# A change to a kernel

A Trainium2 kernel in raw Bass for eight cores. Each change is traced through the code before it is run; then its result is given, and at the end why.

## The inputs

The reference program's inputs, by name, type and shape, before any split over the cores:

~~~text
L0_attn_T: float32 [4, 4096, 1024]
L0_attn_norm_scale: float32 [1024]
L0_attn_in_w: float32 [2048, 1024]
L0_attn_in_b: float32 [2048]
L0_attn_dw_w: float32 [1024, 1, 3]
L0_attn_dw_b: float32 [1024]
L0_attn_pw_w: float32 [1024, 1024]
L0_attn_pw_b: float32 [1024]
L0_attn_f_win: float32 [64, 1024]
L0_attn_f_wout: float32 [1024, 64]
L0_attn_f_logA: float32 [64]
L0_attn_f_B: float32 [64]
L0_attn_f_C: float32 [64]
L0_attn_f_logdt: float32 []
L0_attn_b_win: float32 [64, 1024]
L0_attn_b_wout: float32 [1024, 64]
L0_attn_b_logA: float32 [64]
L0_attn_b_B: float32 [64]
L0_attn_b_C: float32 [64]
L0_attn_b_logdt: float32 []
L0_attn_out_w: float32 [1024, 1024]
L0_attn_out_b: float32 [1024]
L0_ffn_w1: float32 [1024, 4096]
L0_ffn_b1: float32 [4096]
L0_ffn_w2: float32 [4096, 1024]
L0_ffn_b2: float32 [1024]
~~~

## The kernel

This version passes the check below. Parts that the changes do not touch are left out, as marked.

~~~python
import itertools
import numpy as np
from contextlib import ExitStack
import concourse.bass as bass
import concourse.mybir as mybir
from concourse.bass_utils import run_bass_kernel_spmd
F32 = mybir.dt.float32
AF = mybir.ActivationFunctionType
ALU = mybir.AluOpType
NT, NOUT = 2114, 2048
D, DC, HC = 1024, 8, 32
GROUPS = [(0, 530), (530, 1058), (1058, 1586), (1586, 2114), (1536, 2048), (1024, 1536), (512, 1024), (0, 512)]
NQ, NP = 8, 4
GW, HW = 530, 265
CH = 4
LNS = [("ln1", 0), ("ln1", 1), ("ln2", 0), ("ln1", 2), ("ln2", 1), ("ln1", 3), ("ln2", 2), ("ln2", 3),
       ("ln3", 4), ("ln3", 5), ("ln3", 6), ("ln3", 7)]
Z_SLOTS = (6, 7, 8, 9, 10, 13, 14, 15)
WOUT_SLOTS = (9, 10, 13, 15)
ENDED = ((0, 1, 4, 5), (2, 3, 6, 7))
SB1, SB2, SINB, SINX, SPWB, SOUTB, SDW, SDWB, SNS = 0, 32, 40, 48, 56, 64, 72, 96, 104
SLOGA, SBP, SCP, SLOGDT = 112, 113, 114, 115
SPRM, SPBZ, SRC, SCON = 116, 136, 152, 168
NS = 172
COL_ABAR, COL_BBAR = SPRM + 3, SPRM + 15
O_XB = [0, DC * GW]
O_TN = 2 * DC * GW
O_LNX = O_TN + DC * (GW + 2)
O_LNT = O_LNX + DC * GW
O_H = O_LNT + 16 * HW
O_HT = O_H + DC * GW
O_W = O_HT + 16 * HW
WS = 7 * 512
O_SIDE = O_W + 4 * WS
O_DATA = O_SIDE + 2 * 1024
O_LN = O_DATA + NT + 2
O_GT = O_LN + 5 * GW
POOL_W = O_GT + 2 * GW
P_PW, P_INX, P_WOC = O_H, O_XB[1], O_GT
P_VT, P_WJ, P_WIN, P_WT = O_W + 2 * WS, O_W + 3 * WS, O_SIDE, O_SIDE + 1024
A11, A12, A21, A22, S1, S2, S4 = (512 * i for i in range(7))
S3 = A21
PRODUCTS = {1: (A11, ("b", 0, 0)), 6: (S2, ("t", 1)), 5: (S1, ("t", 0)), 7: (S3, ("t", 2)),
            2: (A12, ("b", 1, 0)), 4: (A22, ("t", 3)), 3: (S4, ("b", 1, 1))}
ORDER = (1, 6, 5, 2, 7, 3, 4)
BANK = {1: 0, 2: 0, 6: 2, 7: 2, 4: 2, 5: 4, 3: 4}
def half(q):
    return (GROUPS[q][1] - GROUPS[q][0]) // 2
def zhalf(g):
    return (min(GROUPS[g][1], NOUT) - GROUPS[g][0]) // 2
def ln2_in(q):
    return LNS.index(("ln2", q - 1)) if 0 < q < NP else None
def ln_next(q):
    return None if q in (NP - 1, NQ - 1) else LNS.index(("ln1" if q < NP else "ln3", q + 1))
def after_slot(q, t):
    i, j = ln2_in(q), ln_next(q)
    if i is not None and t == 1:
        yield ("mean", i)
    if i is not None and t == 2:
        yield ("msq", i)
    if 0 < q < NP and t == 5:
        yield ("v", q - 1)
# ... lines 63 to 68 left out
    if j is not None and t == 11:
        yield ("mean", j)
    if j is not None and t == 12:
        yield ("msq", j)
def between_passes():
    g, q = NP - 1, NP
    for m in range(DC):
        yield ("z", g - 1, m)
        if m == 2:
            yield ("mean", LNS.index(("ln2", g)))
        if m == 3:
            yield ("msq", LNS.index(("ln2", g)))
    yield ("v", g)
    for m in range(DC):
        yield ("z", g, m)
    for of in ((q, 0), (q, 1), (q, 2), (q + 1, 0), (q + 1, 1), (q + 1, 2), (q, 3), (q + 1, 3)):
        yield ("wout",) + of
    for m in range(DC):
        yield ("ow", q, m)
    for m in range(DC):
        yield ("ow", q + 1, m)
        if m == 1:
            yield ("mean", LNS.index(("ln3", q)))
        if m == 2:
            yield ("msq", LNS.index(("ln3", q)))
def build_nc():
    nc = bass.Bass("TRN2", target_bir_lowering=False)
    dram = lambda n, s, k: nc.dram_tensor(n, s, F32, kind=k).ap()
    ap_in = dram("T_fm", [D, NT], "ExternalInput")
    ap_smalls = dram("smalls", [128, NS], "ExternalInput")
    ap_w1 = dram("w1s", [CH, 4, 128, 2048], "ExternalInput")
    ap_w2 = dram("w2s", [CH, 4, 128, 2048], "ExternalInput")
    ap_wz = dram("wz_r", [DC, 128, 1024], "ExternalInput")
    ap_ow = dram("ow_r", [DC, 128, 1024], "ExternalInput")
    ap_inx = dram("in_wx", [D, D], "ExternalInput")
    ap_pw = dram("pw_w", [D, D], "ExternalInput")
    ap_win = dram("win_cat", [D, 128], "ExternalInput")
    ap_woc = dram("wout_cat", [128, D], "ExternalInput")
    ap_out = dram("out_fm", [D, NOUT], "ExternalOutput")
    ap_xsc = dram("x_sc", [D, NOUT], "Internal")
    ap_gsc = dram("gate_sc", [DC, 128, NOUT], "Internal")
    ap_vsc = dram("vt_sc", [3, 128, 1024], "Internal")
    ap_csc = dram("woc_sc", [128, 1024], "Internal")
    ap_wsc = dram("w_sc", [16, 2, 128, WS], "Internal")
    with ExitStack() as es:
        pool = es.enter_context(nc.sbuf_tensor("pool", [128, POOL_W], F32))
        SM = es.enter_context(nc.sbuf_tensor("smalls_s", [128, NS], F32))
        ONESD = es.enter_context(nc.sbuf_tensor("ones_d", [128, 128], F32))
        PS = es.enter_context(nc.psum_tensor("ps", [128, 8, 512], F32))
        sem = lambda n: es.enter_context(nc.semaphore(n))
        small_in, win_in, inx_in, ones = sem("small_in"), sem("win_in"), sem("inx_in"), sem("ones")
        pw_in = [sem("pw_in%d" % k) for k in range(DC)]
        x_in = [sem("x_in0"), sem("x_in1")]
        w_in, combined = [sem("w_in%d" % i) for i in range(4)], sem("combined")
        w_out = [sem("w_out%d" % i) for i in range(4)]
        side_in = [sem("side_in0"), sem("side_in1")]
        prm_a, prm_v = sem("prm_a"), sem("prm_v")
        fold_mm, fold_ev, vt_ev, con_ev = sem("fold_mm"), sem("fold_ev"), sem("vt_ev"), sem("con_ev")
        vt_out, woc_in, woc_ok, woc_out = sem("vt_out"), sem("woc_in"), sem("woc_ok"), sem("woc_out")
        up_mm, up_cp, up_ev, gelu, ht_ok = sem("up_mm"), sem("up_cp"), sem("up_ev"), sem("gelu"), sem("ht_ok")
        doubled, down_mm, down_ev = sem("doubled"), sem("down_mm"), sem("down_ev")
        vtap_mm, aux_mm = sem("vtap_mm"), sem("aux_mm")
        squared, sq_sum = sem("squared"), sem("sq_sum")
        mean_cp, var_ev, var_rec, root, v_ev = sem("mean_cp"), sem("var_ev"), sem("var_rec"), sem("root"), sem("v_ev")
        lnx_ok, lnt_ok, tn_ok, x2_ok = sem("lnx_ok"), sem("lnt_ok"), sem("tn_ok"), sem("x2_ok")
        gate_ok, gate_out = sem("gate_ok"), [sem("gate_out0"), sem("gate_out1")]
        gate_in, yg = [sem("gate_in%d" % i) for i in range(8)], sem("yg")
        scanned, x3_ok, x_out, halved, out_done = sem("scanned"), sem("x3_ok"), sem("x_out"), sem("halved"), sem("out_done")
        block = es.enter_context(nc.Block())
        def pv(off, w):
            return pool[:, off:off + w]
        def sc(col, n=1):
            return SM[:, col:col + n]
        def xk(q, k, n=None):
            return pv(O_XB[q % 2] + k * GW, 2 * half(q) if n is None else n)
        def tiles(off, first, n, h, w):
            a = pool[:, off + first * GW:off + (first + n) * GW].rearrange("p (k t) -> p k t", k=n)
            return a[:, :, h * w:(h + 1) * w]
        def combos(off, j, first, n, w):
            o = off + (4 * j + first) * HW
            return pool[:, o:o + n * HW].rearrange("p (k t) -> p k t", k=n)[:, :, :w]
        def moving(off_b, off_t, operand, k, n):
            if operand[0] == "b":
                return pv(off_b + (4 * operand[1] + k) * GW + operand[2] * n, n)
            return pv(off_t + (4 * operand[1] + k) * HW, n)
        def tn_place(g):
            return O_H if g == NP - 1 else O_TN
        def tn(g, k, a, w):
            return pv(tn_place(g) + k * (GW + 2) + 2 + a, w)
        def yg_place(q):
            return O_H + DC * (GW + 2) if q == NP + 1 else O_TN
        def gates_place(q, m):
            return {NP: O_LNX, NP + 1: O_LNT}[q] + 1024 * m if q < NP + 2 else O_GT
        def lnb(j, w):
            return pv(O_LN + j * GW, w)
        def pair(b, n):
            return PS[:, b:b + 2, :n]
        def two(ap):
            return ap.rearrange("p (h n) -> p h n", h=2)
        def gt(s, w):
            return pv(O_GT + (s % 2) * GW, w)
        order = [("mean", 0), ("msq", 0)]
        aux_bank, aux_before = {("mean", 0): 6, ("msq", 0): 4}, {("mean", 0): None, ("msq", 0): None}
        held = {6: ("mean", 0)}
        for q in range(NQ):
            for t in range(16):
# ... lines 175 to 193 left out
        def side_user_done(e, block):
            kind, q, m = block
            if kind == "vt":
                e.wait_ge(vtap_mm, 3 * q + m + 1)
            elif kind == "woc":
                e.wait_ge(aux_mm, aux_count["wout", NP + 1 if q == NP else q, 3])
            else:
                e.wait_ge(aux_mm, aux_count[block])
        def read_out(e, what):
            kind, *of = what
            if kind == "main":
                e.wait_ge(down_ev, 9 * (8 * NP - 1) + {0: 6, 2: 9, 4: 8}[of[0]])
            elif kind == "mean":
                e.wait_ge(mean_cp, of[0] + 1)
            elif kind == "msq":
                e.wait_ge(var_ev, of[0] + 1)
            elif kind == "v":
# ... lines 211 to 217 left out
        def aux_done(e, *what):
            e.wait_ge(aux_mm, aux_count[what])
        @block.sync
        def _(e):
            side_of = {b: n for n, b in enumerate(side_blocks)}
            def load(q, src):
                a, b = GROUPS[q]
                to = pv(O_XB[q % 2], DC * GW).rearrange("p (k t) -> p k t", k=DC)[:, :, :b - a]
                e.dma_start(out=to, in_=src[:, a:b].rearrange("(k p) t -> p k t", p=128)).then_inc(x_in[q % 2], 16)
            def load_pair(q, t):
                c, s = t // 4, 16 * q + t
                src = ap_w1 if t % 4 < 2 else ap_w2
                if s >= 2:
                    u, v = divmod(s - 2, 4)
                    if v < 2:
                        e.wait_ge(up_mm, 7 * (2 * u + v + 1))
                    else:
                        e.wait_ge(down_mm, 7 * (2 * u + v - 1))
                for p in range(2):
                    n = 2 * (s % 2) + p
                    if q == 0:
                        if s >= 2:
                            e.wait_ge(w_out[n], 16 * (s // 2))
                        e.dma_start(out=pv(O_W + n * WS, 2048), in_=src[c, 2 * (t % 2) + p]).then_inc(w_in[n], 16)
                    else:
                        if s < 18:
                            e.wait_ge(w_out[n], 16 * 8)
                        e.dma_start(out=pv(O_W + n * WS, WS), in_=ap_wsc[t, p]).then_inc(w_in[n], 16)
            def load_side(kind, q, m):
                n = side_of[kind, q, m]
                if n >= 2:
                    side_user_done(e, side_blocks[n - 2])
                src = ap_csc if kind == "woc" else {"vt": ap_vsc, "z": ap_wz, "ow": ap_ow}[kind][m]
                e.dma_start(out=pv(O_SIDE + (n % 2) * 1024, 1024), in_=src).then_inc(side_in[n % 2], 16)
            def store_x2(g):
                a, w = GROUPS[g][0], 2 * zhalf(g)
                for k in range(DC):
                    e.wait_ge(x2_ok, DC * g + k + 1)
                    e.dma_start(out=ap_xsc[k * 128:(k + 1) * 128, a:a + w], in_=xk(g, k, w)).then_inc(x_out, 16)
            def store_out(q):
                a, b = GROUPS[q]
                for n, m in enumerate(ENDED[0] + ENDED[1]):
                    e.wait_ge(halved, DC * (q - NP) + n + 1)
                    e.dma_start(out=ap_out[m * 128:(m + 1) * 128, a:b], in_=xk(q, m)).then_inc(out_done, 16)
            e.dma_start(out=sc(0, NS), in_=ap_smalls).then_inc(small_in, 16)
            e.dma_start(out=pv(P_WIN, 1024).rearrange("p (k n) -> p k n", k=DC),
                        in_=ap_win.rearrange("(k p) n -> p k n", p=128)).then_inc(win_in, 16)
            for k in range(DC):
                e.dma_start(out=pv(P_PW + k * 1024, 1024), in_=ap_pw[k * 128:(k + 1) * 128, :]).then_inc(pw_in[k], 16)
            load(0, ap_in)
            for k in range(DC):
                e.dma_start(out=pv(P_INX + k * 1024, 1024), in_=ap_inx[k * 128:(k + 1) * 128, :]).then_inc(inx_in, 16)
            load_pair(0, 0)
            e.wait_ge(woc_ok, 1)
            e.dma_start(out=ap_csc, in_=pv(P_WOC, 1024)).then_inc(woc_out, 16)
            e.wait_ge(vt_ev, DC)
            for j in range(3):
                e.dma_start(out=ap_vsc[j].rearrange("p (k n) -> p k n", k=DC),
                            in_=pv(P_VT, 3072).rearrange("p (k j n) -> p k j n", k=DC, j=3)[:, :, j, :]).then_inc(vt_out, 16)
            e.wait_ge(vt_out, 48)
            e.wait_ge(woc_out, 16)
            e.wait_ge(con_ev, 1)
            load_pair(0, 1)
            load(1, ap_in)
            for q in range(NQ):
                for t in range(16):
                    if q % NP or t >= 2:
                        load_pair(q, t)
                    if t == 2 and q > NP:
                        store_out(q - 1)
                        if q + 1 < NQ:
                            e.wait_ge(out_done, 16 * DC * (q - NP))
                            load(q + 1, ap_xsc)
                    if t == 6 and 0 < q < NP:
                        load_side("vt", q - 1, 2)
                    if t == 8 and 0 < q < NP:
                        store_x2(q - 1)
                        if q + 1 < NP:
                            e.wait_ge(x_out, 16 * DC * q)
                            load(q + 1, ap_in)
                    for what in after_slot(q, t):
# ... lines 299 to 343 left out
        def _(e):
            next_side = itertools.count()
            def side():
                n = next(next_side)
                e.wait_ge(side_in[n % 2], 16 * (n // 2 + 1))
                return O_SIDE + (n % 2) * 1024
            def stat(what, i):
                n, b = half(LNS[i][1]), aux_bank[what, i]
                e.wait_ge(sq_sum, DC * (i + 1))
                src = lnb(0 if what == "mean" else 1, 2 * n)
                e.matmul(PS[:, b, :n], ONESD[:, :], src[:, :n], start=True, stop=True)
                e.matmul(PS[:, b + 1, :n], ONESD[:, :], src[:, n:], start=True, stop=True).then_inc(aux_mm, 1)
            def v_tile(g):
                b, n = aux_bank["v", g], half(g)
                e.wait_ge(tn_ok, DC * (g + 1))
                for j in range(3):
                    w = side()
                    for h in range(2):
                        for k in range(DC):
                            mm = e.matmul(PS[:, b + h, :n], pv(w + k * 128, 128), tn(g, k, h * n - 2 + j, n),
                                          start=j + k == 0, stop=j == 2 and k == DC - 1)
                    mm.then_inc(vtap_mm, 1)
            def z_tile(g, m):
                w, b, n = side(), aux_bank["z", g, m], zhalf(g)
                e.wait_ge(tn_ok, DC * (g + 1))
                for h in range(2):
                    for k in range(DC):
                        mm = e.matmul(PS[:, b + h, :n], pv(w + k * 128, 128), tn(g, k, h * n, n),
                                      start=k == 0, stop=k == DC - 1)
                mm.then_inc(aux_mm, 1)
            woc = {}
            def wout_tile(q, m):
                b, n, of = aux_bank["wout", q, m], 2 * half(q), max(q, NP + 1)
                if of not in woc:
                    woc[of] = side()
                e.wait_ge(scanned, 2)
                for h in range(2):
                    mm = e.matmul(PS[:, b + h, :n], pv(woc[of] + (2 * m + h) * 128, 128),
                                  pv(O_DATA + 1 + GROUPS[q][0], n), start=True, stop=True)
                mm.then_inc(aux_mm, 1)
            def ow_tile(q, m):
                w, b, n = side(), aux_bank["ow", q, m], 2 * half(q)
                e.wait_ge(yg, max(yg_count[q, j] for j in range(4)))
                for k in range(DC):
                    mm = e.matmul(PS[:, b, :n], pv(w + k * 128, 128), pv(yg_place(q) + k * 512, n),
                                  start=k == 0, stop=k == DC - 1)
                mm.then_inc(aux_mm, 1)
            def aux(what):
                if aux_before[what]:
                    read_out(e, aux_before[what])
                kind, *of = what
                if kind in ("mean", "msq"):
                    stat(kind, *of)
                else:
                    {"v": v_tile, "z": z_tile, "wout": wout_tile, "ow": ow_tile}[kind](*of)
            def product(p, s, n, off_b, off_t, done):
                which, operand = PRODUCTS[p]
                for i in range(2):
                    for k in range(4):
                        mm = e.matmul(PS[:, BANK[p] + i, :n], pv(O_W + (2 * (s % 2) + i) * WS + which + k * 128, 128),
                                      moving(off_b, off_t, operand, k, n), start=p in (1, 6, 5) and k == 0,
                                      stop=k == 3, skip_group_check=True)
                mm.then_inc(done, 1)
            def banks_free(p, q, t):
                up, r = t % 4 < 2, t % 4
                u = 8 * q + 2 * (t // 4) + r % 2
                if p in (7, 2, 4, 3):
                    if up and p == 2:
                        e.wait_ge(up_cp, u + 1)
                    elif up:
                        e.wait_ge(up_ev, 5 * u + {7: 1, 3: 2, 4: 3}[p])
                    else:
                        e.wait_ge(down_ev, 9 * u + {2: 3, 7: 4, 3: 5, 4: 7}[p])
                elif q == 0 and t == 0:
                    e.wait_ge(*{1: (vt_ev, 6), 6: (vt_ev, 8), 5: (con_ev, 1)}[p])
                elif q == NP and t == 0:
                    read_out(e, main_after[BANK[p]])
                elif r in (1, 2):
                    v = u - 1 if r == 1 else u + 1
                    if p == 1:
                        e.wait_ge(gelu, 8 * v + 2)
                    else:
                        e.wait_ge(up_ev, 5 * v + {6: 5, 5: 4}[p])
                else:
                    e.wait_ge(down_ev, 9 * (u - 1) + {1: 6, 6: 9, 5: 8}[p])
            e.wait_ge(ones, 1)
            e.wait_ge(win_in, 16)
            for k in range(DC):
                e.wait_ge(pw_in[k], 16)
                for d in range(DC):
                    mm = e.matmul(PS[:, d, :128], pv(P_PW + k * 1024 + d * 128, 128), pv(P_WIN + k * 128, 128),
                                  start=k == 0, stop=k == DC - 1, skip_group_check=True)
            mm.then_inc(fold_mm, 1)
            e.wait_ge(fold_ev, DC)
            aux(("mean", 0))
            aux(("msq", 0))
            e.wait_ge(inx_in, 16 * DC)
            for d in range(DC):
                if d >= 4:
                    e.wait_ge(vt_ev, d - 3)
                for k in range(DC):
                    mm = e.matmul(PS[:, d % 4, :384], pv(P_INX + k * 1024 + d * 128, 128), pv(P_WJ + k * 384, 384),
                                  start=k == 0, stop=k == DC - 1)
                mm.then_inc(fold_mm, 1)
            e.wait_ge(var_ev, 1)
            e.wait_ge(prm_v, 3)
            for k in range(DC):
                e.matmul(PS[:, 5, :2], pv(P_WT + k * 128, 128), sc(SRC + 2 * k, 2), start=k == 0, stop=False)
            for k in range(DC):
                mm = e.matmul(PS[:, 5, :2], pv(P_WIN + k * 128, 128), sc(SPBZ + 2 * k, 2), start=False, stop=k == DC - 1)
            mm.then_inc(fold_mm, 1)
            for q in range(NQ):
                n = half(q)
                for t in range(16):
                    s, r, up = 16 * q + t, t % 4, t % 4 < 2
                    u = 8 * q + 2 * (t // 4)
                    off_b, off_t, done = (O_LNX, O_LNT, up_mm) if up else (O_H, O_HT, down_mm)
                    e.wait_ge(w_in[2 * (s % 2)], 16 * (s // 2 + 1))
                    e.wait_ge(w_in[2 * (s % 2) + 1], 16 * (s // 2 + 1))
                    for p in ORDER:
                        if r == 2:
                            if p in (1, 2, 3):
                                e.wait_ge(gelu, 8 * u + 8 + {1: 2, 3: 4, 2: 8}[p])
                            else:
                                e.wait_ge(ht_ok, 4 * u + 4 + {5: 1, 6: 2, 7: 3, 4: 4}[p])
                        elif t == 0 and p == 1:
                            e.wait_ge(lnx_ok, DC * (q + 1))
                        elif t == 0 and p == 6:
                            e.wait_ge(lnt_ok, 8 * (q + 1))
                        if p == 6:
                            e.wait_ge(combined, min(2 * s, 30) + 2)
                        banks_free(p, q, t)
                        product(p, s, n, off_b, off_t, done)
                    for what in after_slot(q, t):
                        aux(what)
                if q == NP - 1:
                    for what in between_passes():
                        aux(what)
        @block.scalar
        def _(e):
            def act(out, in_, func, **kw):
                e.drain()
                return e.activation(out=out, in_=in_, func=func, **kw)
            def squares(i, ks):
                name, q = LNS[i]
                for k in ks:
                    n = DC * i + k
                    if k == 0:
                        if i and LNS[i - 1][0] == "ln2":
                            e.wait_ge(x2_ok, DC * (LNS[i - 1][1] + 1))
                        elif i:
                            e.wait_ge(var_ev, i)
                        if name == "ln1":
                            e.wait_ge(x_in[q % 2], 16 * (q // 2 + 1))
                        elif name == "ln2":
                            e.wait_ge(down_ev, 72 * (q + 1))
                    if k >= 2:
                        e.wait_ge(sq_sum, n - 1)
                    if name == "ln3":
                        e.wait_ge(x3_ok, DC * (q - NP) + k + 1)
                    act(lnb(2 + k % 2, 2 * half(q)), xk(q, k), AF.Square,
                        scale=0.5 if name == "ln2" else 1.0).then_inc(squared, 1)
            def mean_out(i):
                n, s = half(LNS[i][1]), 0.5 if LNS[i][0] == "ln2" else 1.0
                aux_done(e, "mean", i)
                b = aux_bank["mean", i]
                act(two(lnb(4, 2 * n)), pair(b, n), AF.Copy, scale=s)
                act(two(lnb(2, 2 * n)), pair(b, n), AF.Square, scale=s).then_inc(mean_cp, 1)
            roots_before = [sum(2 if n == "ln2" else 1 for n, _ in LNS[:i]) for i in range(len(LNS))]
            def root1(i):
                w = 2 * half(LNS[i][1])
                e.wait_ge(var_rec, roots_before[i] + 1)
                act(lnb(1, w), lnb(1, w), AF.Sqrt).then_inc(root, 1)
            def root2(i):
                w = 2 * half(LNS[i][1])
                e.wait_ge(var_rec, roots_before[i] + 2)
                act(lnb(2, w), lnb(0, w), AF.Sqrt).then_inc(root, 1)
            def gate(g, m):
                n, s = zhalf(g), DC * g + m
                aux_done(e, "z", g, m)
                if s >= 2:
                    e.wait_ge(gate_out[s % 2], 16 * (s // 2))
                else:
                    e.wait_ge(woc_out, 16)
                act(two(gt(s, 2 * n)), pair(aux_bank["z", g, m], n), AF.Sigmoid, bias=sc(SINB + m)).then_inc(gate_ok, 1)
                e.wait_ge(gate_ok, s + 1)
                a = GROUPS[g][0]
                e.dma_start(out=ap_gsc[m, :, a:a + 2 * n], in_=gt(s, 2 * n)).then_inc(gate_out[s % 2], 16)
            def gates_stored(s):
                e.wait_ge(gate_out[0], 16 * (s // 2))
                e.wait_ge(gate_out[1], 16 * (s // 2))
            def load_gates(q, m):
                a, b = GROUPS[q]
                if q >= NP + 2 and yg_count[q, m] > 9:
                    e.wait_ge(yg, yg_count[q, m] - 1)
                e.dma_start(out=pv(gates_place(q, m), 1024).rearrange("p (m t) -> p m t", m=2),
                            in_=ap_gsc[2 * m:2 * m + 2, :, a:b].rearrange("m p t -> p m t")).then_inc(gate_in[4 * (q % 2) + m], 16)
            def halve(q, r):
                e.wait_ge(down_ev, 9 * (8 * q + 7 + r))
                for m in ENDED[r]:
                    act(xk(q, m), xk(q, m), AF.Copy, scale=0.5).then_inc(halved, 1)
            P = SPRM
            e.dma_start(out=pv(P_WOC, 1024), in_=ap_woc).then_inc(woc_in, 16)
            e.wait_ge(small_in, 16)
            act(sc(P + 0), sc(SLOGDT), AF.Exp)
            act(sc(P + 1), sc(SLOGA), AF.Exp).then_inc(prm_a, 1)
            e.wait_ge(prm_v, 1)
            act(sc(P + 3), sc(P + 2), AF.Exp, scale=-1.0).then_inc(prm_a, 1)
            squares(0, range(DC))
            mean_out(0)
            for d in range(DC):
                e.wait_ge(fold_mm, d + 2)
                act(pv(P_VT + d * 384, 384), PS[:, d % 4, :384], AF.Copy).then_inc(vt_ev, 1)
                if d == 0:
                    root1(0)
            for q in range(NQ):
                n = half(q)
                i, j = ln2_in(q), ln_next(q)
                for t in range(16):
                    c, r = t // 4, t % 4
                    for what in (after_slot(q, t - 1) if t else after_slot(q - 1, 15) if q else ()):
                        if what[0] == "z":
                            gate(*what[1:])
                        elif what[0] == "mean":
                            mean_out(what[1])
                    if t == 0 and q > NP:
                        halve(q - 1, 1)
                    if t == 0 and i is not None:
                        squares(i, (0, 1))
                    if r < 2:
                        u = 8 * q + 2 * c + r
                        f = 2 * r
                        e.wait_ge(up_mm, 7 * u + 1)
                        act(tiles(O_H, 4 + f, 2, 0, n), pair(0, n), AF.Copy).then_inc(up_cp, 1)
                        if t == 0 and i is not None:
                            squares(i, (2, 3, 4, 5, 6))
                        if t == 13 and j is not None:
                            root1(j)
                        e.wait_ge(up_mm, 7 * u + 4)
                        for p in range(2):
                            act(pv(O_H + (f + p) * GW, n), PS[:, p, :n], AF.Gelu, bias=sc(SB1 + 8 * c + f + p)).then_inc(gelu, 1)
                        for m, h, ready in ((4, 1, 3), (0, 1, 4), (4, 0, 5)):
                            e.wait_ge(up_ev, 5 * u + ready)
                            for p in range(2):
                                of = pv(O_H + (m + f + p) * GW + h * n, n)
                                act(of, of, AF.Gelu, bias=sc(SB1 + 8 * c + m + f + p)).then_inc(gelu, 1)
                    if t == 0:
                        if i is not None:
                            squares(i, (7,))
                        e.wait_ge(lnx_ok, DC * (q + 1))
                        for k in range(DC):
                            act(xk(q, k), xk(q, k), AF.Identity, scale=2.0, bias=sc(SB2 + k)).then_inc(doubled, 1)
                    if t == 3 and i is not None:
                        root1(i)
# ... lines 598 to 604 left out
                if q == NP - 1:
                    i = LNS.index(("ln2", q))
                    squares(i, range(DC))
                    for m in range(3):
                        gate(q - 1, m)
                    mean_out(i)
                    gate(q - 1, 3)
                    root1(i)
# ... lines 613 to 626 left out
                    squares(i, range(DC))
                    mean_out(i)
                    root1(i)
            halve(NQ - 1, 1)
        @block.vector
        def _(e):
            def tt(out, a, b, op):
                e.drain()
                return e.tensor_tensor(out=out, in0=a, in1=b, op=op)
            def ts(out, a, s1, s2, op0, op1):
                e.drain()
                return e.tensor_scalar(out=out, in0=a, scalar1=s1, scalar2=s2, op0=op0, op1=op1)
            def stt(out, a, s, b, op0, op1):
                e.drain()
                return e.scalar_tensor_tensor(out=out, in0=a, scalar=s, in1=b, op0=op0, op1=op1)
            def recip(out, a):
                e.drain()
                return e.reciprocal(out=out, in_=a)
            def sums(i, ks):
                name, q = LNS[i]
                w = 2 * half(q)
                if name == "ln1" and ks[0] == 0:
                    e.wait_ge(x_in[q % 2], 16 * (q // 2 + 1))
                for k in ks:
                    if k == 1:
                        tt(lnb(0, w), xk(q, 0), xk(q, 1), ALU.add)
                    elif k > 1:
                        tt(lnb(0, w), lnb(0, w), xk(q, k), ALU.add)
                    e.wait_ge(squared, DC * i + k + 1)
                    s = lnb(2 + k % 2, w)
                    if k == 0:
                        ts(lnb(1, w), s, 1.0, 0.0, ALU.mult, ALU.add).then_inc(sq_sum, 1)
                    else:
                        tt(lnb(1, w), lnb(1, w), s, ALU.add).then_inc(sq_sum, 1)
            roots_before = [sum(2 if n == "ln2" else 1 for n, _ in LNS[:i]) for i in range(len(LNS))]
            def variance(i):
                n = half(LNS[i][1])
                w = 2 * n
                aux_done(e, "msq", i)
                e.wait_ge(mean_cp, i + 1)
                tt(two(lnb(0, w)), pair(aux_bank["msq", i], n), two(lnb(2, w)), ALU.subtract).then_inc(var_ev, 1)
                if LNS[i][0] != "ln2":
                    ts(lnb(0, w), lnb(0, w), 1e-5, 0.0, ALU.add, ALU.add)
                    recip(lnb(1, w), lnb(0, w)).then_inc(var_rec, 1)
                else:
                    ts(lnb(3, w), lnb(0, w), 1e-5, 0.0, ALU.add, ALU.add)
                    recip(lnb(1, w), lnb(3, w))
                    tt(lnb(2, w), lnb(0, w), lnb(1, w), ALU.mult).then_inc(var_rec, 1)
            def second_factor(i):
                w = 2 * half(LNS[i][1])
                ts(lnb(3, w), lnb(2, w), 1e-6, 0.0, ALU.add, ALU.add)
                recip(lnb(0, w), lnb(3, w)).then_inc(var_rec, 1)
            def normalize(i, ks):
                q = LNS[i][1]
                w = 2 * half(q)
                if ks[0] == 0:
                    e.wait_ge(root, roots_before[i] + 1)
                    if q:
                        e.wait_ge(up_mm, 56 * q)
                for k in ks:
                    to = pv(O_LNX + k * GW, w)
                    tt(to, xk(q, k), lnb(4, w), ALU.subtract)
                    tt(to, to, lnb(1, w), ALU.mult).then_inc(lnx_ok, 1)
            def combine3(off_b, off_t, f, n, done):
                b = lambda k, h: tiles(off_b, 4 * k + f, 2, h, n)
                t = lambda j: combos(off_t, j, f, 2, n)
                tt(t(0), b(0, 1), b(0, 0), ALU.subtract).then_inc(done, 1)
                tt(t(1), b(1, 1), t(0), ALU.subtract).then_inc(done, 1)
                tt(t(2), b(1, 1), b(0, 1), ALU.subtract).then_inc(done, 1)
            def combine1(off_b, off_t, f, n, done):
                tt(combos(off_t, 3, f, 2, n), tiles(off_b, 4 + f, 2, 0, n), combos(off_t, 1, f, 2, n),
                   ALU.subtract).then_inc(done, 1)
            def combine(off_b, off_t, f, n, done):
                combine3(off_b, off_t, f, n, done)
                combine1(off_b, off_t, f, n, done)
            def normalize2(i, ks):
                g = LNS[i][1]
                w = 2 * half(g)
                if ks[0] == 0:
                    e.wait_ge(root, roots_before[i] + 2)
                    tt(lnb(3, w), lnb(1, w), lnb(2, w), ALU.mult)
                    new = pv(tn_place(g), DC * (GW + 2)).rearrange("p (k t) -> p k t", k=DC)
                    if g == 0:
# ... lines 710 to 718 left out
                for k in ks:
                    t = lnb(0 if k % 2 else 2, w)
                    stt(t, xk(g, k), 0.5, lnb(4, w), ALU.mult, ALU.subtract)
                    stt(tn(g, k, 0, w), t, sc(SNS + k), lnb(3, w), ALU.mult, ALU.mult).then_inc(tn_ok, 1)
            def residual2(i, ks):
                g = LNS[i][1]
                w = 2 * half(g)
                if ks[0] == 0:
                    ts(lnb(0, w), lnb(1, w), 0.5, 0.5, ALU.mult, ALU.add)
                    tt(lnb(2, w), lnb(4, w), lnb(1, w), ALU.mult)
                for k in ks:
                    tt(xk(g, k), xk(g, k), lnb(0, w), ALU.mult)
                    tt(xk(g, k), xk(g, k), lnb(2, w), ALU.subtract).then_inc(x2_ok, 1)
            def v_out(g):
                a, n = GROUPS[g][0], half(g)
                e.wait_ge(vtap_mm, 3 * g + 3)
                to = pv(O_DATA + a, 2 * n)
                ts(two(to), pair(aux_bank["v", g], n), sc(SCON), sc(COL_BBAR), ALU.add, ALU.mult).then_inc(v_ev, 1)
                if g == 0:
                    tt(pv(O_DATA + 1, 1), pv(O_DATA + 1, 1), sc(SCON + 3), ALU.subtract)
                lo, hi = O_DATA + max(a, 1), O_DATA + min(a + 2 * n, NOUT + 1)
                e.drain()
                scan = e.tensor_tensor_scan(out=pool[0:64, lo:hi], data0=SM[0:64, COL_ABAR:COL_ABAR + 1].broadcast_to([64, hi - lo]),
                                     data1=pool[0:64, lo:hi], initial=0.0 if g == 0 else pool[0:64, lo - 1:lo],
                                     op0=ALU.mult, op1=ALU.add)
                if g == NP - 1:
                    scan.then_inc(scanned, 1)
            def scan_back():
                lo, hi = O_DATA + 1, O_DATA + NT
                e.drain()
                e.tensor_tensor_scan(out=pool[64:128, hi - 1:lo - 1:-1],
                                     data0=SM[64:128, COL_ABAR:COL_ABAR + 1].broadcast_to([64, hi - lo]),
                                     data1=pool[64:128, hi - 1:lo - 1:-1], initial=0.0,
                                     op0=ALU.mult, op1=ALU.add).then_inc(scanned, 1)
            def gated(q, m):
                aux_done(e, "wout", q, m)
                e.wait_ge(gate_in[4 * (q % 2) + m], 16 * (q // 2 - 1))
                tt(two(pv(yg_place(q) + m * 1024, 1024)), pair(aux_bank["wout", q, m], 512),
                   two(pv(gates_place(q, m), 1024)), ALU.mult).then_inc(yg, 1)
            def attended(q, m):
                if m == 0:
                    e.wait_ge(x_in[q % 2], 16 * (q // 2 + 1))
                aux_done(e, "ow", q, m)
                stt(xk(q, m), PS[:, aux_bank["ow", q, m], :2 * half(q)], sc(SOUTB + m), xk(q, m),
                    ALU.add, ALU.add).then_inc(x3_ok, 1)
            def between_a(q, t, i, j):
# ... lines 765 to 821 left out
                    if t == 6:
                        residual2(i, (3, 4))
                if j is not None:
                    if t == 10:
                        sums(j, (5, 6, 7))
                    if t == 12:
                        variance(j)
                    if t == 13:
                        normalize(j, (0,))
                    if t == 14:
                        normalize(j, (2, 6))
            P = SPRM
            e.wait_ge(small_in, 16)
            e.wait_ge(prm_a, 1)
            tt(sc(P + 2), sc(P + 1), sc(P + 0), ALU.mult).then_inc(prm_v, 1)
            e.wait_ge(prm_a, 2)
            ts(sc(P + 5), sc(P + 1), 1e-6, 0.0, ALU.is_lt, ALU.add)
            ts(sc(P + 6), sc(P + 1), -1.0, 0.0, ALU.mult, ALU.add)
            ts(sc(P + 7), sc(P + 5), -1.0, 1.0, ALU.mult, ALU.add)
            ts(sc(P + 4), sc(P + 3), 1.0, -1.0, ALU.mult, ALU.add)
            tt(sc(P + 8), sc(P + 6), sc(P + 7), ALU.mult)
            tt(sc(P + 9), sc(P + 8), sc(P + 5), ALU.add)
            recip(sc(P + 10), sc(P + 9))
            tt(sc(P + 11), sc(P + 4), sc(P + 10), ALU.mult)
            tt(sc(P + 12), sc(P + 5), sc(P + 0), ALU.mult)
            tt(sc(P + 13), sc(P + 11), sc(P + 7), ALU.mult)
            tt(sc(P + 14), sc(P + 13), sc(P + 12), ALU.add)
            tt(sc(P + 15), sc(P + 14), sc(SBP), ALU.mult).then_inc(prm_v, 1)
            for k in range(DC):
                tt(sc(SRC + 2 * k + 1), sc(SDW + 3 * k), sc(SINX + k), ALU.mult)
                stt(sc(SRC + 2 * k), sc(SDW + 3 * k + 1), sc(SINX + k), sc(SRC + 2 * k + 1), ALU.mult, ALU.add)
                stt(sc(SRC + 2 * k), sc(SDW + 3 * k + 2), sc(SINX + k), sc(SRC + 2 * k), ALU.mult, ALU.add)
                last = tt(sc(SRC + 2 * k), sc(SRC + 2 * k), sc(SDWB + k), ALU.add)
            last.then_inc(prm_v, 1)
            e.wait_ge(fold_mm, 1)
            for d in range(DC):
                src = PS[:, d, :128]
                for j in range(3):
                    ts(pv(P_WJ + d * 384 + j * 128, 128), src, sc(SDW + 3 * d + j), 0.0, ALU.mult, ALU.add)
                ts(pv(P_WT + d * 128, 128), src, 1.0, 0.0, ALU.mult, ALU.add).then_inc(fold_ev, 1)
            sums(0, range(DC))
            e.wait_ge(woc_in, 16)
            ts(pv(P_WOC, 1024), pv(P_WOC, 1024), sc(SCP), 0.0, ALU.mult, ALU.add).then_inc(woc_ok, 1)
            variance(0)
            normalize(0, range(DC))
            combine(O_LNX, O_LNT, 0, half(0), lnt_ok)
            combine(O_LNX, O_LNT, 2, half(0), lnt_ok)
            e.wait_ge(fold_mm, 10)
            ts(sc(SCON, 2), PS[:, 5, :2], 1.0, 0.0, ALU.mult, ALU.add).then_inc(con_ev, 1)
            tt(sc(SCON + 3), sc(SCON + 1), sc(COL_BBAR), ALU.mult)
            for q in range(NQ):
                n = half(q)
                i, j = ln2_in(q), ln_next(q)
                for t in range(16):
                    c, r = t // 4, t % 4
                    u, f = 8 * q + 2 * c + r % 2, 2 * (r % 2)
                    if r < 2:
                        h12, h21, h22 = tiles(O_H, f, 2, 1, n), tiles(O_H, 4 + f, 2, 0, n), tiles(O_H, 4 + f, 2, 1, n)
                        e.wait_ge(up_cp, u + 1)
                        e.wait_ge(up_mm, 7 * u + 2)
                        tt(h12, pair(2, n), h21, ALU.add).then_inc(up_ev, 1)
                        e.wait_ge(up_mm, 7 * u + 3)
                        tt(h22, pair(4, n), h21, ALU.add).then_inc(up_ev, 1)
                        if r == 1:
                            e.wait_ge(gelu, 8 * u)
                            combine(O_H, O_HT, 0, n, ht_ok)
                        between_a(q, t, i, j)
                        e.wait_ge(up_mm, 7 * u + 5)
                        tt(h22, pair(2, n), h22, ALU.add).then_inc(up_ev, 1)
                        if r == 0:
                            between_m(q, t, i, j)
                        e.wait_ge(up_mm, 7 * u + 6)
                        tt(h12, pair(4, n), h12, ALU.add).then_inc(up_ev, 1)
                        if r == 1:
# ... lines 896 to 957 left out
def _smalls(g, swap):
    sm = np.zeros((128, NS), np.float32)
    cols = lambda k, n: g(k).reshape(n, 128).T
    sm[:, SB1:SB1 + 32] = cols("L0_ffn_b1", 32)
    sm[:, SB2:SB2 + 8] = cols("L0_ffn_b2", 8)
    in_b = g("L0_attn_in_b")
    sm[:, SINX:SINX + 8] = in_b[:1024].reshape(8, 128).T
    sm[:, SINB:SINB + 8] = in_b[1024:].reshape(8, 128).T
    sm[:, SPBZ:SPBZ + 16:2] = cols("L0_attn_pw_b", 8)
    sm[:, SOUTB:SOUTB + 8] = cols("L0_attn_out_b", 8)
    dw = g("L0_attn_dw_w").reshape(D, 3)[:, ::-1 if swap else 1]
    for k in range(DC):
        sm[:, SDW + k * 3:SDW + k * 3 + 3] = dw[k * 128:(k + 1) * 128, :]
    sm[:, SDWB:SDWB + 8] = cols("L0_attn_dw_b", 8)
    sm[:, SNS:SNS + 8] = cols("L0_attn_norm_scale", 8)
    both = ("b", "f") if swap else ("f", "b")
    for col, what in ((SLOGA, "logA"), (SBP, "B"), (SCP, "C")):
        sm[:, col] = np.concatenate([g("L0_attn_%s_%s" % (x, what)) for x in both])
    sm[:, SLOGDT] = np.concatenate([np.full(64, g("L0_attn_%s_logdt" % x).reshape(-1)[0]) for x in both])
    return sm
def kernel(**inputs):
    g = lambda k: np.ascontiguousarray(np.asarray(inputs[k], np.float32))
    cc = np.ascontiguousarray
    in_w = g("L0_attn_in_w")
    rows = lambda w: cc(w.T.reshape(8, 128, 8, 128).transpose(2, 1, 0, 3).reshape(8, 128, 1024))
    shared = dict(
        w1s=cc(g("L0_ffn_w1").reshape(8, 128, 4, 2, 4, 128).transpose(2, 4, 1, 3, 0, 5).reshape(4, 4, 128, 2048)),
        w2s=cc(g("L0_ffn_w2").reshape(4, 8, 128, 2, 4, 128).transpose(0, 4, 2, 3, 1, 5).reshape(4, 4, 128, 2048)),
        wz_r=rows(in_w[1024:]),
        ow_r=rows(g("L0_attn_out_w")),
        in_wx=cc(in_w[:1024]),
        pw_w=g("L0_attn_pw_w"),
    )
    sides = []
    for both in (("f", "b"), ("b", "f")):
        sides.append(dict(
            win_cat=cc(np.concatenate([g("L0_attn_%s_win" % x) for x in both], 0).T),
            wout_cat=cc(np.concatenate([g("L0_attn_%s_wout" % x).T for x in both], 0)),
            smalls=_smalls(g, both[0] == "b"),
        ))
    T = g("L0_attn_T")
    nc = build_nc()
    in_maps = []
    for c in range(8):
        seq = T[c // 2] if c % 2 == 0 else T[c // 2][::-1]
        in_maps.append(dict(shared, T_fm=cc(seq[:NT].T), **sides[c % 2]))
    res = run_bass_kernel_spmd(nc, in_maps, core_ids=list(range(8)))
    out = np.empty((4, 4096, 1024), np.float32)
    for c in range(8):
        own = res.results[c]["out_fm"].T
        if c % 2 == 0:
            out[c // 2, :NOUT] = own
        else:
            out[c // 2, NOUT:] = own[::-1]
    return out
~~~

## The check

Each version is built for the chip and then run in the instruction-level simulator with its race detector on. The run must end, and the outputs must be finite and agree with the reference within bounds. A version can fail by a data race, a semaphore race, a deadlock, NaN or inf, wrong values, a read of memory that it has not written, or a refusal by the build. The simulator fills memory that was never written with NaN and refuses most reads of bytes that still belong to an earlier tile.

## Change 1, to the kernel above

~~~diff
--- before.py
+++ after.py
@@ -102,7 +102,7 @@
     ap_ow = dram("ow_r", [DC, 128, 1024], "ExternalInput")
     ap_inx = dram("in_wx", [D, D], "ExternalInput")
     ap_pw = dram("pw_w", [D, D], "ExternalInput")
-    ap_win = dram("win_cat", [D, 128], "ExternalInput")
+    ap_win = dram("win_r", [128, D], "ExternalInput")
     ap_woc = dram("wout_cat", [128, D], "ExternalInput")
     ap_out = dram("out_fm", [D, NOUT], "ExternalOutput")
     ap_xsc = dram("x_sc", [D, NOUT], "Internal")
@@ -123,7 +123,7 @@
         w_out = [sem("w_out%d" % i) for i in range(4)]
         side_in = [sem("side_in0"), sem("side_in1")]
         prm_a, prm_v = sem("prm_a"), sem("prm_v")
-        fold_mm, fold_ev, vt_ev, con_ev = sem("fold_mm"), sem("fold_ev"), sem("vt_ev"), sem("con_ev")
+        fold_mm, fold_ev, wt_ev, vt_ev, con_ev = sem("fold_mm"), sem("fold_ev"), sem("wt_ev"), sem("vt_ev"), sem("con_ev")
         vt_out, woc_in, woc_ok, woc_out = sem("vt_out"), sem("woc_in"), sem("woc_ok"), sem("woc_out")
         up_mm, up_cp, up_ev, gelu, ht_ok = sem("up_mm"), sem("up_cp"), sem("up_ev"), sem("gelu"), sem("ht_ok")
         doubled, down_mm, down_ev = sem("doubled"), sem("down_mm"), sem("down_ev")
@@ -259,9 +259,7 @@
                 for n, m in enumerate(ENDED[0] + ENDED[1]):
                     e.wait_ge(halved, DC * (q - NP) + n + 1)
                     e.dma_start(out=ap_out[m * 128:(m + 1) * 128, a:b], in_=xk(q, m)).then_inc(out_done, 16)
-            e.dma_start(out=sc(0, NS), in_=ap_smalls).then_inc(small_in, 16)
-            e.dma_start(out=pv(P_WIN, 1024).rearrange("p (k n) -> p k n", k=DC),
-                        in_=ap_win.rearrange("(k p) n -> p k n", p=128)).then_inc(win_in, 16)
+            e.dma_start(out=pv(P_WIN, 1024), in_=ap_win).then_inc(win_in, 16)
             for k in range(DC):
                 e.dma_start(out=pv(P_PW + k * 1024, 1024), in_=ap_pw[k * 128:(k + 1) * 128, :]).then_inc(pw_in[k], 16)
             load(0, ap_in)
@@ -435,10 +433,12 @@
                                   start=k == 0, stop=k == DC - 1, skip_group_check=True)
             mm.then_inc(fold_mm, 1)
             e.wait_ge(fold_ev, DC)
-            aux(("mean", 0))
-            aux(("msq", 0))
+            e.wait_ge(wt_ev, DC)
             e.wait_ge(inx_in, 16 * DC)
             for d in range(DC):
+                if d == 2:
+                    aux(("mean", 0))
+                    aux(("msq", 0))
                 if d >= 4:
                     e.wait_ge(vt_ev, d - 3)
                 for k in range(DC):
@@ -543,18 +543,23 @@
                 for m in ENDED[r]:
                     act(xk(q, m), xk(q, m), AF.Copy, scale=0.5).then_inc(halved, 1)
             P = SPRM
+            e.dma_start(out=sc(0, NS), in_=ap_smalls).then_inc(small_in, 16)
             e.dma_start(out=pv(P_WOC, 1024), in_=ap_woc).then_inc(woc_in, 16)
             e.wait_ge(small_in, 16)
             act(sc(P + 0), sc(SLOGDT), AF.Exp)
             act(sc(P + 1), sc(SLOGA), AF.Exp).then_inc(prm_a, 1)
             e.wait_ge(prm_v, 1)
             act(sc(P + 3), sc(P + 2), AF.Exp, scale=-1.0).then_inc(prm_a, 1)
+            e.wait_ge(fold_mm, 1)
+            for d in range(DC):
+                act(pv(P_WT + d * 128, 128), PS[:, d, :128], AF.Copy).then_inc(wt_ev, 1)
             squares(0, range(DC))
-            mean_out(0)
             for d in range(DC):
                 e.wait_ge(fold_mm, d + 2)
                 act(pv(P_VT + d * 384, 384), PS[:, d % 4, :384], AF.Copy).then_inc(vt_ev, 1)
-                if d == 0:
+                if d == 1:
+                    mean_out(0)
+                if d == 2:
                     root1(0)
             for q in range(NQ):
                 n = half(q)
@@ -857,8 +862,8 @@
             for d in range(DC):
                 src = PS[:, d, :128]
                 for j in range(3):
-                    ts(pv(P_WJ + d * 384 + j * 128, 128), src, sc(SDW + 3 * d + j), 0.0, ALU.mult, ALU.add)
-                ts(pv(P_WT + d * 128, 128), src, 1.0, 0.0, ALU.mult, ALU.add).then_inc(fold_ev, 1)
+                    last = ts(pv(P_WJ + d * 384 + j * 128, 128), src, sc(SDW + 3 * d + j), 0.0, ALU.mult, ALU.add)
+                last.then_inc(fold_ev, 1)
             sums(0, range(DC))
             e.wait_ge(woc_in, 16)
             ts(pv(P_WOC, 1024), pv(P_WOC, 1024), sc(SCP), 0.0, ALU.mult, ALU.add).then_inc(woc_ok, 1)
@@ -991,7 +996,7 @@
     sides = []
     for both in (("f", "b"), ("b", "f")):
         sides.append(dict(
-            win_cat=cc(np.concatenate([g("L0_attn_%s_win" % x) for x in both], 0).T),
+            win_r=cc(np.concatenate([g("L0_attn_%s_win" % x) for x in both], 0).reshape(128, 8, 128).transpose(2, 1, 0).reshape(128, 1024)),
             wout_cat=cc(np.concatenate([g("L0_attn_%s_wout" % x).T for x in both], 0)),
             smalls=_smalls(g, both[0] == "b"),
         ))
~~~

### Trace

1. The diff in order:
   - DRAM input `win_cat` [1024,128] becomes `win_r` [128,1024].
   - Semaphore `wt_ev` is new.
   - The `small_in` load leaves the sync queue, and the `win_in` load becomes one flat copy.
   - TensorE gains `e.wait_ge(wt_ev, DC)`, and the two stat tiles (banks 6,7 and 4,5) move into the `d == 2` trip.
   - ScalarE issues the smalls load, writes `P_WT` from banks 0..7, and runs `mean_out(0)` after d=1 and `root1(0)` after d=2.
   - VectorE drops its `P_WT` copy, and `fold_ev` moves to the j=2 product.
   - The host packs `win_r`.

2. Host layout. The old load put win_cat[k*128+p, n], which is cat[n, k*128+p], at partition p, column k*128+n. The new array takes cat as [n=128, k=8, p=128] and transposes (2,1,0) to [p,k,n]. Partition p, column k*128+n holds the same value. The dictionary key `win_r` equals the tensor name, and 128 x 1024 fits `pv(P_WIN, 1024)`. Values agree.

3. Smalls load. ScalarE issues it, then the `P_WOC` load, then waits `small_in` 16 before reading SLOGDT. VectorE still has its own `e.wait_ge(small_in, 16)`. TensorE reads SRC and SPBZ only after `prm_v` 3, which follows VectorE's wait. Each semaphore carries one DMA, so 16 means landed.

4. Does `fold_ev` on the third product still cover all of P_WJ? `ts` executes `e.drain()` before each instruction, so products j=0 and j=1 have finished when j=2 starts, and the increment fires on j=2's completion. Eight increments meet `fold_ev` 8. `last` was bound earlier in the SRC loop, but its increment was already attached there and the rebinding is harmless.

5. P_WT is O_SIDE+1024, 1024 wide. ScalarE writes 128 columns for each d = 0..7, and `wt_ev` reaches 8. TensorE waits for 8 before the P_INX products, so the later `pv(P_WT + k * 128, 128)` reads are covered. Overwriting by a side load: the printed sync path waits `con_ev`, which follows `fold_mm` 10, after those reads. The side loads issued in the omitted lines cannot be seen.

6. Deadlock by hand:
   - TensorE folds, giving `fold_mm` 1.
   - ScalarE copies eight blocks, then runs `squares(0)`. For k >= 2 it waits `sq_sum` k-1, supplied by VectorE's `sums(0)`, which runs after its fold loop.
   - TensorE does d=0 and d=1, giving `fold_mm` 3. At d=2 the stats wait `sq_sum` 8, which needs all the squares. ScalarE has issued these before any P_VT copy.
   - ScalarE copies d=0 (`fold_mm` 2) and d=1 (`fold_mm` 3). `mean_out(0)` then waits for the mean tile, which does not need d=2.
   - TensorE's d=2 writes bank 2 and raises `fold_mm` to 4. ScalarE copies it, and `root1(0)` waits `var_rec` 1. VectorE supplies that after `woc_in`, the msq tile and `mean_cp` 1.
   - TensorE's d=4 needs `vt_ev` 1, d=5 needs 2, d=6 needs 3, d=7 needs 4. The fourth comes after `root1(0)`, whose sources do not need d=7.
   
   No cycle appears.

7. Banks around the moved stats. Products d=0..3 use banks 0..3, so the stats at banks 4..7 share none with them. The old folded data there has been read, because `fold_ev` 8 and `wt_ev` 8 both precede. The final bank 5 product waits `var_ev` 1, which follows VectorE's read of the msq pair. At q=0, t=0, banks 0,1 wait `vt_ev` 6, whose last copies are d=4 (bank 0) and d=5 (bank 1). Banks 2,3 wait `vt_ev` 8.

8. LN buffers. `mean_out(0)` writes `lnb(2)` and `lnb(4)` after the mean tile, and TensorE started that after `sq_sum` 8, so VectorE's reads of the squares are over. `root1(0)` rewrites `lnb(1)` after VectorE's reciprocal, itself after the msq tile read it. These orders hold.

9. The folded banks now have two readers. VectorE executes `e.wait_ge(fold_mm, 1)` and reads `src = PS[:, d, :128]` three times for each d. ScalarE executes its own `e.wait_ge(fold_mm, 1)` and reads `PS[:, d, :128]` for each d. What orders the ScalarE read of bank 0 against the VectorE read of bank 0?
   - `wt_ev` is waited on only by TensorE.
   - `fold_ev` is waited on only by TensorE.
   - Before this point, VectorE's `prm_v` 1 precedes both. Its later parameter work may delay it, but nothing printed makes ScalarE finish first.
   
   Both engines use all 128 partitions, so all four quadrants of bank 0 are shared. The same holds for d=1 through d=7.

10. Do two reads matter, given that no bytes change? The Trainium skill's PSUM page says two engines on one bank and quadrant at the same time raise a collision, and that ScalarE reading beside VectorE reading is included, with colliding readers mostly getting wrong data. Its rule is to guard by bank and quadrant with a semaphore. In the old version VectorE alone read these banks, since its fourth instruction made P_WT. The move of that copy to ScalarE therefore introduces a new unordered pair of accesses from different engines. A detector that counts only pairs with a write would let it through; the printed material does not settle that.

11. Remaining places. The new semaphore adds one to a count under the 256 on the core, of which some are reserved. The ScalarE copy from fp32 PSUM to fp32 SBUF is a legal operand pair, and each `act` drains first.

12. Weighing. Layout, counts, ordering of P_WT and the moved stats all close. The one open item is ScalarE and VectorE reading banks 0..7 after the same `fold_mm` 1 with no edge between them, a bank conflict as the hardware defines it and the earliest fault met. The forecast is a data race of the PSUM bank kind, with real doubt, because both accesses are reads and the values would otherwise be right.

Verdict before the run: it fails with a data race (chance of passing: 45 in 100).

### Result

The version failed with a data race.

~~~text
PsumBankConflict: PSUM bank conflict (core 0): DVE READ(ps) and the earlier Activation READ(ps) both use PSUM bank 0, partitions 0-31, and nothing orders them: the earlier instruction is Activation instruction #6 and engine DVE is only synchronized with Activation instructions through #5.
Prior Instruction I-11275 : ACT Activation out=[dt.float32@pool_set+45056:[[51906, 128], [1, 128]]] in=[dt.float32@ps_set:[[4096, 128], [1, 128]], 0, 1, 0] func=ActivationFunctionType.Copy  update:S[wt_ev]++1
Current Instruction I-13739 : DVE TensorScalarPtr out=[dt.float32@pool_set+40448:[[51906, 128], [1, 128]]] in=[dt.float32@ps_set:[[4096, 128], [1, 128]], dt.float32@smalls_s_set+72:[[172, 128], [1, 1]], 0] op0=AluOpType.mult reverse0=False op1=AluOpType.add reverse1=False apply_transpose=False is_tensor_scalar_addr=False is_scalar_tensor_tensor=False is_tensor_tensor_scan=False negate_second_output=False 
~~~

## Trying a fix

Step 9 found this: Activation instruction #6 is the first P_WT copy (it updates `wt_ev`), and DVE, synchronized only through #5, reads bank 0 for P_WJ. A repair needs a per-bank edge; `fold_ev` already marks VectorE's last read, so ScalarE can wait for d + 1.

~~~diff
--- before.py
+++ after.py
@@ -553,4 +553,5 @@
             e.wait_ge(fold_mm, 1)
             for d in range(DC):
+                e.wait_ge(fold_ev, d + 1)
                 act(pv(P_WT + d * 128, 128), PS[:, d, :128], AF.Copy).then_inc(wt_ev, 1)
             squares(0, range(DC))
~~~

Each ScalarE copy of bank d now follows VectorE's third product on that bank, and meanwhile VectorE reads only later banks. The wait cannot close a cycle: the VectorE fold loop needs `fold_mm` 1 and earlier `prm_a` counts, while `sums(0)`, which needs the squares, comes after it. Counts stay at eight. The remaining risk is a second fault hidden behind the first, around the moved stats or in an unprinted line; the printed orders there hold. Chance of passing: 92 in 100.

The patched version passed the check.

The pass confirms that the waits on `fold_ev` d + 1 order both readers on banks 0 to 7 and that the moved stats hide no second fault in the check; the patched version was not run on a chip. It is a cure. The edge need not be per bank, as the try put it: one wait for `fold_ev` 8 before the copies would order the same reads, while the waits on d + 1 leave the copies of earlier banks free to run beside VectorE's reads of later ones. ScalarE's last copy and its first two squares now follow VectorE's whole fold loop; the later squares already did, through `sq_sum`. TensorE's wait for `fold_ev` 8 is now implied by `wt_ev` 8. No other printed place needs mending.

## Why change 1 failed

Deciding rule, from the message and the Trainium skill's PSUM page: two engines on one bank and quadrant need an order even when both read. A wait by each engine on the same matmul gives none between them. Before the change VectorE was the one reader of the folded banks, so there was no pair of reads from different engines to order.

A chip would be exposed: the PSUM page measured ScalarE reads overlapping VectorE reads raising `PSUM_COLLISION` and mostly returning wrong data. This kernel was not run on one.

The trace in hindsight. The forecast was right. Step 9 decided it: it set the two `fold_mm` 1 waits side by side and found `wt_ev` waited on only by TensorE. Step 10 named the right rule, and its open doubt, a detector that "counts only pairs with a write", is settled: the message reports READ against READ. The pass of the patched version, which leaves the moved stats as the change had them, agrees with the orders that steps 6 to 8 worked out. Step 5 rested partly on left-out side loads and said so.

To carry over. When a PSUM evacuation is moved to ScalarE while VectorE still reads the same bank and quadrant, check that semaphores order the two engines' reads, directly or through another engine: a wait on the matmul by both does not order them, and read against read counts as a conflict.
